# Cross-attention, gated token mixing and a top-two mixture of experts

A Trainium2 kernel in raw Bass, and a series of changes to it. Each change is traced through the code, then its result is given.

Each engine runs its own program inside one block, and named semaphores order the programs. The expert stage sorts token rows into `SLOT_TILES` slot tiles of 128 rows. Tile 0 is built on chip by `early_features(0)` from the one-hot `late_at[0]`, and every tile, tile 0 included for its `slot_meta` column, is gathered by Pool from the DRAM `table` into six `slot_sb` buffers. For each tile TensorE turns the rows and computes the two hidden halves, ScalarE applies `ACT.Silu`, VectorE multiplies the halves, and `project` gives the output that `weigh_output` scales by `slot_meta`. All tiles but the last two are stored by indirect DMA into `planes`, and those two are added in PSUM by `spread_late`.

## The inputs

The reference program's inputs, by name, type and shape:

~~~text
x: float32 [32, 32, 128]
ctx_1024: float32 [32, 257, 128]
L0_xattn_wq: float32 [128, 128]
L0_xattn_bq: float32 [128]
L0_xattn_wk: float32 [128, 128]
L0_xattn_bk: float32 [128]
L0_xattn_wv: float32 [128, 128]
L0_xattn_bv: float32 [128]
L0_xattn_wo: float32 [128, 128]
L0_xattn_bo: float32 [128]
L0_attn_WA: float32 [128, 128]
L0_attn_WB: float32 [128, 128]
L0_attn_WAf: float32 [128, 128]
L0_attn_WBf: float32 [128, 128]
L0_attn_w1: float32 [1, 128]
L0_attn_w2: float32 [1, 128]
L0_attn_b: float32 [1]
L0_attn_Wc: float32 [1, 128]
L0_ffn_gate_kernel: float32 [128, 8]
L0_ffn_w0: float32 [8, 128, 512]
L0_ffn_w1: float32 [8, 128, 512]
L0_ffn_wo: float32 [8, 512, 128]
~~~

## The kernel

This version passes the check below. Parts that the changes do not touch are left out, as marked.

~~~python
from contextlib import ExitStack
import concourse.bass as bass
from concourse import mybir
F32 = mybir.dt.float32
F32R = mybir.dt.float32r
BF16 = mybir.dt.bfloat16
F16 = mybir.dt.float16
I32 = mybir.dt.int32
U32 = mybir.dt.uint32
ALU = mybir.AluOpType
ACT = mybir.ActivationFunctionType
AX = mybir.AxisListType
B, SQ, D = 32, 32, 128
SKV = 257
KEYS = 256
H, HD = 16, 8
G, J = 4, 4
TOK = B * SQ
NT = TOK // 128
BPT = 128 // SQ
E, F, FC = 8, 512, 4
HALF = TOK // 2
HT = NT // 2
TOPK = 2
SLOT_TILES = (TOPK * TOK + E * 127) // 128
SLOT_BUFS = 6
Y_BUFS = 4
LATE = 2
STORED = SLOT_TILES - LATE
TABLE_ROWS = TOPK * TOK
ROW = D + 2
EPS = 1e-5
Q_SCALE = float(HD) ** -0.5
W_Q, W_K, W_V, W_O, W_B, W_BF = (slice(n * D, (n + 1) * D) for n in range(6))
V_BQ, V_BK, V_BV, V_W1, V_W2, V_B = (slice(n, n + 1) for n in range(6))
KV_BUFS, CTX_BUFS = 4, 3
EARLY = 1
FAR = 4096
GROUPS = ((0, 3), (3, 6), (6, 8))
HEAD_GROUPS = ((0, 1), (1, 4), (4, 6), (6, 8))
LATE_TILES = (4, 8)
def build(nc, x, ctx_keys, ctx_last, weights, mix_back, vectors, rows, gate, w01, wo, out):
    with ExitStack() as stack:
        def sb(name, shape, dt=F32):
            return stack.enter_context(nc.sbuf_tensor(name, shape, dt))
        def sem(name):
            return stack.enter_context(nc.semaphore(name))
        x_tok = sb("x_tok", [128, NT, D])
        x1_tok = sb("x1_tok", [128, NT, D])
# ... lines 50 to 109 left out
        n_tiles = sb("n_tiles", [128, E])
        first_tile = sb("first_tile", [128, E])
        end_tile = sb("end_tile", [128, E])
        pick_rank = sb("pick_rank", [128, TOPK, NT, E])
        rank_of = sb("rank_of", [128, TOPK, NT])
        rank_at = sb("rank_at", [128, TOPK, NT], U32)
        rank_tile = sb("rank_tile", [128, TOPK, NT], U32)
        first_of = sb("first_of", [128, TOPK, NT])
        slot_tile = sb("slot_tile", [128, TOPK, NT])
        slot_in_tile = sb("slot_in_tile", [128, TOPK, NT])
        early_rank = sb("early_rank", [128, NT, EARLY])
        far_slot_nos = sb("far_slot_nos", [128, 128])
        seven_less = sb("seven_less", [128, E])
        overflow = sb("overflow", [128, TOPK, NT])
        row_back = sb("row_back", [128, TOPK, NT])
        slot_nos = sb("slot_nos", [128, 128], F16)
        in_tile = sb("in_tile", [128, TOPK * NT, SLOT_TILES], F16)
        row_in_tile = sb("row_in_tile", [128, TOPK * NT, SLOT_TILES], F16)
        at_slot = sb("at_slot", [128, TOPK * NT, 128], F16)
        slot_row = sb("slot_row", [128, SLOT_TILES], U32)
        tile_after = sb("tile_after", [1, SLOT_TILES, E])
        tile_expert_f = sb("tile_expert_f", [1, SLOT_TILES])
        tile_expert = sb("tile_expert", [1, SLOT_TILES], I32)
        rows_tok = sb("rows_tok", [128, NT, TOPK, ROW])
        empty_row = sb("empty_row", [128, ROW])
        w01_sb = sb("w01_sb", [128, E, 2, F])
        wo_sb = sb("wo_sb", [128, E, FC, D])
        table_loader = sb("table_loader", [128, 1])
        slot_sb = [sb(f"slot_sb{n}", [128, ROW]) for n in range(SLOT_BUFS)]
        slot_meta = sb("slot_meta", [128, SLOT_TILES, 2])
        slot_ft = [sb(f"slot_ft{n}", [128, 128]) for n in range(2)]
        silu_sb = [sb(f"silu_sb{n}", [128, F]) for n in range(2)]
        w01_now = [sb(f"w01_now{n}", [128, 2, F]) for n in range(2)]
# ... lines 143 to 147 left out
        late_token = [sb(f"late_token{n}", [128, 1]) for n in range(LATE)]
        late_at = [z_ft[:, 0:TOK].rearrange("p (t r) -> p t r", r=128), sb("late_at1", [128, NT, 128])[:]]
        out_sb = norm_tok
        zero_rows = sb("zero_rows", [128, D])
        planes = nc.dram_tensor("planes", (TOPK * TOK, D), F32).ap()
        table = nc.dram_tensor("table", (TABLE_ROWS + 1, ROW), F32).ap()
        bank = [stack.enter_context(nc.psum_tensor(f"bank{n}", [128, 512], F32)) for n in range(8)]
# ... lines 155 to 173 left out
        masks_ready, scales_ready, scale_rows_ready, spread_done, spread_read, att_ready = (
            sem(n) for n in ("masks_ready", "scales_ready", "scale_rows_ready", "spread_done", "spread_read", "att_ready"))
        slot_turned, slot_ft_ready, gate_half_done, up_half_done, silu_ready, hid_ready = (
            sem(n) for n in ("slot_turned", "slot_ft_ready", "gate_half_done", "up_half_done",
                             "silu_ready", "hid_ready"))
        meta_kept = sem("meta_kept")
# ... lines 180 to 183 left out
        pool_step, dve_step = sem("pool_step"), sem("dve_step")
        consts_ready, xbo_ready, blocks_ready = (
            sem(n) for n in ("consts_ready", "xbo_ready", "blocks_ready"))
        ctx_first_in = sem("ctx_first_in")
        head_var, head_shift, late_normed, head_turned, head_ft_ready, head_q_done, head_q_ready = (
# ... lines 189 to 194 left out
            [sem(f"{name}{g}") for g in range(len(GROUPS))]
            for name in ("normed", "norm_turned", "norm_ft_ready", "z_ready", "edges_ready"))
        kl_done, kl_ready, wo_done = sem("kl_done"), sem("kl_ready"), sem("wo_done")
        mix_in, mix_ready, vectors_done, mixed_done, gamma_ready, u_x1_ready = (
            sem(n) for n in ("mix_in", "mix_ready", "vectors_done", "mixed_done", "gamma_ready", "u_x1_ready"))
        last_rows_ready = sem("last_rows_ready")
        logits_done, top_ready, top_w_ready, chosen_ready, ranks_done = (
            sem(n) for n in ("logits_done", "top_ready", "top_w_ready", "chosen_ready", "ranks_done"))
        empty_ready, twin_ready, tile_expert_ready, x2_ready = (
            sem(n) for n in ("empty_ready", "twin_ready", "tile_expert_ready", "x2_ready"))
        row_in_tile_ready, at_slot_ready, slot_row_done, slot_row_ready = (
            sem(n) for n in ("row_in_tile_ready", "at_slot_ready", "slot_row_done", "slot_row_ready"))
        early_rank_ready = sem("early_rank_ready")
        early_at_ready = [sem(f"early_at_ready{n}") for n in range(EARLY)]
        block = stack.enter_context(nc.Block())
        def tile(t):
            return slice(t * 128, (t + 1) * 128)
        def half(n):
            return slice(n * HALF, (n + 1) * HALF)
        def half_tiles(n):
            return slice(n * HT, (n + 1) * HT)
        def group(g):
            return range(*GROUPS[g])
        def group_tiles(g):
            return slice(*GROUPS[g])
        def group_tokens(g):
            return slice(128 * GROUPS[g][0], 128 * GROUPS[g][1])
        def group_batches(g):
            return slice(BPT * GROUPS[g][0], BPT * GROUPS[g][1])
        def group_columns(g):
            return slice(0, 128 * len(group(g)))
# ... lines 226 to 229 left out
        def z_batches(g):
            return z_ft[:, group_tokens(g)].rearrange("p (b q) -> p b q", q=SQ)
        def mixed(g, t):
            return mixed_bank[g][:, (D + 1) * t:(D + 1) * (t + 1)]
        def y_stores(s):
            return 16 * (s // Y_BUFS + 1)
        def late_step(b):
            i = LATE_TILES[0] + (b - 1) // 2
            if b < 1 or i >= LATE_TILES[1]:
                return None, None
            return ("turn", "queries")[(b - 1) % 2], i
        def slot_loads(s):
            return 16 * (s // SLOT_BUFS + 1)
        @block.sync
        def _(sp):
# ... lines 245 to 268 left out
            for g in range(len(GROUPS)):
                for c in range(TOPK):
# ... lines 271 to 274 left out
                    sp.dma_start(table[TOK * c + tokens.start:TOK * c + tokens.stop, :].rearrange("(t p) r -> p t r", p=128),
                                 rows_tok[:, group_tiles(g), c, :]).then_inc(table_stored, 16)
            for s in range(STORED - Y_BUFS, STORED):
                sp.wait_ge(y_stored[s % Y_BUFS], y_stores(s))
# ... lines 279 to 289 left out
        def _(pool):
            steps = [0]
            def own(ins):
                steps[0] += 1
                ins.then_inc(pool_step, 1)
                pool.wait_ge(pool_step, steps[0])
# ... lines 296 to 312 left out
            def late_normalise(i):
                pool.tensor_scalar(norm_tok[:, i, :], x_tok[:, i, :], mean_var[:, i, 0:1], rstd[:, i:i + 1],
                                   ALU.subtract, ALU.mult).then_inc(late_normed, 1)
            own(pool.memset(minus_half[:], -0.5))
            own(pool.memset(ident[:], 0.0))
            pool.affine_select(out=ident[:], in_=ident[:], compare_op=ALU.not_equal, fill=1.0, base=0,
                               pattern=[[-1, 128]], channel_multiplier=1).then_inc(consts_ready, 1)
            own(pool.memset(head_block[:], 1.0))
            own(pool.affine_select(out=head_block[:], in_=head_block[:], compare_op=ALU.is_ge, fill=0.0,
# ... lines 322 to 326 left out
            def expert_constants():
# ... lines 328 to 332 left out
                pool.iota(expert_no[:], [[1, E]], base=0, channel_multiplier=0,
                          allow_small_or_imprecise_dtypes=True).then_inc(consts_ready, 1)
                pool.memset(zero_rows[:], 0.0).then_inc(zero_ready, 1)
                own(pool.memset(empty_row[:], 0.0))
                pool.memset(empty_row[:, D + 1:ROW], float(TOPK * TOK)).then_inc(empty_ready, 1)
                pool.iota(rows_tok[:, :, :, D + 1], [[1, NT], [TOK, TOPK]], base=0, channel_multiplier=NT,
                          allow_small_or_imprecise_dtypes=True).then_inc(consts_ready, 1)
                pool.iota(token_no[:], [[1, NT], [NT, 128]], base=0, channel_multiplier=0,
                          allow_small_or_imprecise_dtypes=True).then_inc(token_no_ready, 1)
                pool.iota(tile_starts[:], [[128, E]], base=0, channel_multiplier=0,
                          allow_small_or_imprecise_dtypes=True).then_inc(consts_ready, 1)
                pool.iota(tile_no[:], [[1, SLOT_TILES]], base=0, channel_multiplier=0,
                          allow_small_or_imprecise_dtypes=True).then_inc(consts_ready, 1)
                pool.iota(row_back[:], [[-TOK, TOPK], [-128, NT]], base=TABLE_ROWS, channel_multiplier=-1,
                          allow_small_or_imprecise_dtypes=True).then_inc(consts_ready, 1)
                pool.iota(far_slot_nos[:], [[1, 128]], base=-FAR, channel_multiplier=0,
                          allow_small_or_imprecise_dtypes=True).then_inc(consts_ready, 1)
                pool.iota(seven_less[:], [[-1, E]], base=E - 1, channel_multiplier=0,
                          allow_small_or_imprecise_dtypes=True).then_inc(consts_ready, 1)
                pool.iota(slot_nos[:], [[1, 128]], base=0, channel_multiplier=0,
                          allow_small_or_imprecise_dtypes=True).then_inc(consts_ready, 1)
                pool.memset(ones[:], 1.0).then_inc(consts_ready, 1)
                own(pool.memset(before[:], 1.0))
                own(pool.memset(expert_before[:], 1.0))
                pool.affine_select(out=before[:], in_=before[:], compare_op=ALU.is_gt, fill=0.0, base=0,
                                   pattern=[[1, 128]], channel_multiplier=-1).then_inc(consts_ready, 1)
                pool.affine_select(out=expert_before[:], in_=expert_before[:], compare_op=ALU.is_gt, fill=0.0,
                                   base=0, pattern=[[1, E], [-1, E]], channel_multiplier=0).then_inc(consts_ready, 1)
            def mix_constants(m):
                if m == 0:
                    pool.memset(z_ft[:], 0.0).then_inc(mix_ready, 1)
                    pool.tensor_copy(end_sb[:, 0:D], ident[:])
                    pool.tensor_copy(end_sb[:, D:D + 1], vec_sb[:, V_W2]).then_inc(mix_ready, 1)
                elif m == 1:
                    pool.memset(first_ft[:], 0.0)
                    pool.tensor_tensor(mix_sb[:, 0, 0:D], w_sb[:, W_B], ident[:], ALU.subtract).then_inc(mix_ready, 1)
                else:
                    pool.memset(end_ft[:], 0.0)
                    pool.tensor_copy(mix_sb[:, 1, 0:D], w_sb[:, W_BF]).then_inc(mix_ready, 1)
            def residual(i):
                pool.wait_ge(row_in, 16)
                pool.wait_ge(x_in[min(i, 1)], 16)
                pool.tensor_tensor(x1_tok[:, i, :], x_tok[:, i, :], row_sb[:, 0, :], ALU.add).then_inc(xbo_ready, 1)
            def last_key(b):
                if b >= KV_BUFS:
                    pool.wait_ge(scores_done, G * (b - KV_BUFS + 1))
                pool.tensor_copy(kv_sb[b % KV_BUFS][:, 0, KEYS:SKV], k_last[:, b:b + 1]).then_inc(k_last_ready, 1)
            def queries(i):
                if i >= 2:
                    pool.wait_ge(scores_done, G * BPT * (i - 1))
                if i < LATE_TILES[0]:
                    pool.wait_ge(head_q_ready, 1)
                else:
                    pool.wait_ge(late_q_ready, i - LATE_TILES[0] + 1)
                shape = [128, BPT, J, SQ]
# ... lines 388 to 391 left out
            def keep_last(b):
                pool.wait_ge(probs_ready, G * (b + 1))
                pool.tensor_copy(sum_last[:, 1, b, :], p_sb[b % 2][:, :, KEYS]).then_inc(last_kept, 1)
            def add_heads(b):
                pool.wait_ge(o_masked_ready, b + 1)
                m, h = o_masked[b % 2], o_half[b % 2]
                pool.tensor_tensor(h[:], m[:, 0:2, :], m[:, 2:4, :], ALU.add).then_inc(o_half_ready, 1)
                pool.wait_ge(o_half_ready, b + 1)
                pool.tensor_tensor(o_ft[:, SQ * b:SQ * (b + 1)], h[:, 0, :], h[:, 1, :], ALU.add).then_inc(o_added, 1)
# ... lines 401 to 414 left out
            for b in range(B + 2):
                if b + 2 < B:
                    last_key(b + 2)
                if 1 <= b <= B:
                    keep_last(b - 1)
                if b % BPT == 1 and b + BPT < B:
                    queries(b // BPT + 1)
                if b == B:
                    spread_scales(NT - 1)
                if b >= 2:
                    add_heads(b - 2)
                if b % BPT == 1 and BPT < b < B:
                    spread_scales(b // BPT - 1)
                if b in (0, 3):
                    head_inverse_roots(2 + b // 3)
                if b < 2 * (NT - LATE_TILES[0]) and b % 2 == 0:
                    late_normalise(LATE_TILES[0] + b // 2)
                if b % BPT == 2 and 2 <= b // BPT < 5:
                    mix_constants(b // BPT - 2)
                if b % BPT in (0, 3) and 2 <= b // BPT < 6:
                    residual(2 * (b // BPT - 2) + b % BPT // 3)
            inverse_roots(1)
# ... lines 437 to 443 left out
            for g in range(len(GROUPS)):
                t = group_tiles(g)
                pool.wait_ge(normed[g], 2)
                pool.tensor_copy(rows_tok[:, t, 1, 0:D], rows_tok[:, t, 0, 0:D]).then_inc(twin_ready, 1)
            def gather(s):
                pool.indirect_dma_start(slot_sb[s % SLOT_BUFS][:], None, table,
                                        bass.IndirectOffsetOnAxis(slot_row[:, s:s + 1], 0)
                                        ).then_inc(slot_in[s % SLOT_BUFS], 16)
            pool.wait_ge(early_rank_ready, 1)
            for t in range(NT):
                pool.tensor_scalar(late_at[0][:, t, :], far_slot_nos[:], early_rank[:, t, 0:1], None, ALU.is_equal
                                   ).then_inc(early_at_ready[0], 1)
            pool.wait_ge(table_stored, 16 * (TOPK * len(GROUPS) + 1))
            pool.wait_ge(slot_row_ready, 1)
            for s in range(SLOT_BUFS):
                gather(s)
            last_row = pool.to_reg(TOPK * TOK - 1)
            pool.wait_ge(planes_cleared, 16 * TOPK)
            for s in range(STORED):
                pool.wait_ge(y_ready, s + 1)
                pool.indirect_dma_start(
                    planes, bass.IndirectOffsetOnAxis(y_row[s % Y_BUFS][:], 0), y_sb[s % Y_BUFS][:], None,
                    bounds_check=last_row, oob_is_err=False).then_inc(y_stored[s % Y_BUFS], 16)
                if s + SLOT_BUFS < SLOT_TILES:
                    pool.wait_ge(slot_turned, s + 1)
                    pool.wait_ge(meta_kept, s + 1)
                    gather(s + SLOT_BUFS)
            for n in range(2):
                t = half_tiles(n)
# ... lines 473 to 477 left out
        def _(act):
            def normalise(nth, g, src, dst):
                act.wait_ge(shift_ready, 2 * (nth - 1) + g + 1)
                for t in group(g):
                    last = act.activation(dst[:, t, :], src[:, t, :], ACT.Identity, scale=rstd[:, t:t + 1],
                                          bias=shift[:, t:t + 1])
                last.then_inc(normed[g], 1)
            def shifted_features(g):
                act.wait_ge(norm_turned[g], 1)
                act.wait_ge(mix_ready, 4)
                u = turn1_bank[g][:, group_columns(g)].rearrange("p (b q) -> p b q", q=SQ)
                act.activation(z_batches(g)[:, :, 1:SQ], u[:, :, 1:SQ], ACT.Copy).then_inc(z_ready[g], 1)
                act.activation(end_ft[:, group_batches(g), SQ - 1:SQ], u[:, :, SQ - 1:SQ], ACT.Copy)
                act.activation(first_ft[:, group_batches(g), 0:1], u[:, :, 0:1], ACT.Copy).then_inc(edges_ready[g], 1)
            def gates(g):
                act.wait_ge(mixed_done, g + 1)
                columns = mixed_bank[g][:, 0:(D + 1) * len(group(g))].rearrange("p (t c) -> p t c", c=D + 1)[:, :, D]
                act.activation(gamma[:, group_tiles(g)], columns, ACT.Sigmoid, bias=vec_sb[:, V_B]).then_inc(gamma_ready, 1)
            def features(g):
                act.wait_ge(norm_turned[g], 2)
                act.activation(norm_ft[:, group_tokens(g)], turn2_bank[g][:, group_columns(g)], ACT.Copy
                               ).then_inc(norm_ft_ready[g], 1)
# ... lines 500 to 504 left out
            def head_normalise(n):
                act.wait_ge(head_shift, n + 1)
                for t in range(*HEAD_GROUPS[n]):
                    last = act.activation(norm_tok[:, t, :], x_tok[:, t, :], ACT.Identity, scale=rstd[:, t:t + 1],
                                          bias=shift[:, t:t + 1])
                last.then_inc(head_normed[n], 1)
            def head_features(n, src):
                act.wait_ge(head_turned, n + 1)
                t = slice(128 * HEAD_GROUPS[n][0], 128 * HEAD_GROUPS[n][1])
                act.activation(norm_ft[:, t], src, ACT.Copy).then_inc(head_ft_ready, 1)
            head_normalise(0)
            head_features(0, pt_bank[0][:, 0:128])
            act.wait_ge(vec_in, 16)
            act.wait_ge(kl_done, 1)
            act.activation(k_last[:], s_bank[0][:, 0:B], ACT.Identity, bias=vec_sb[:, V_BK])
            act.activation(v_last[:], s_bank[0][:, B:2 * B], ACT.Copy).then_inc(kl_ready, 1)
            def softmax(b):
                if b >= 2:
                    act.wait_ge(pt_done, 2 * (b - 1))
                    act.wait_ge(last_kept, b - 1)
                for g in range(G):
                    act.wait_ge(max_ready, G * b + g + 1)
                    act.activation(p_sb[b % 2][:, g, :], s_bank[g][:, 0:SKV], ACT.Exp, bias=neg_max[b % 2][:, g:g + 1],
                                   accum_out=sum_last[:, 0, b, g:g + 1]).then_inc(probs_ready, 1)
            def turned(b):
                for t in range(2):
                    act.wait_ge(pt_done, 2 * b + t + 1)
                    if b >= 2:
                        act.wait_ge(pv_done, b - 1)
                    act.activation(pt_sb[b % 2][:, t, :], pt_bank[t][:], ACT.Copy).then_inc((pt0_ready, pt1_ready)[t], 1)
            head_normalise(1)
            for b in range(B + 1):
# ... lines 537 to 548 left out
            gates(1)
            normalise(2, 0, x2_tok, rows_tok[:, :, 0, 0:D])
            gates(2)
            features(0)
            normalise(2, 1, x2_tok, rows_tok[:, :, 0, 0:D])
            features(1)
            for g in range(len(GROUPS)):
                act.wait_ge(top_ready, g + 1)
                for c in range(TOPK):
                    act.activation(rows_tok[:, group_tiles(g), c, D], top_d[:, group_tiles(g)], ACT.Sigmoid,
                                   scale=1.0 - 2.0 * c).then_inc(top_w_ready, 1)
            act.activation(table_loader[:], minus_half[:, 0:1], ACT.Silu)
            def slot_features(s):
                act.wait_ge(slot_turned, s + 1)
                if s >= 2:
                    act.wait_ge(up_half_done, s - 1)
                act.activation(slot_ft[s % 2][:], bank[7][:, 0:128], ACT.Copy).then_inc(slot_ft_ready, 1)
            def gate_weights(s):
                expert = act.value_load(tile_expert[0:1, s:s + 1], min_val=0, max_val=E - 1)
                act.wait_ge(gate_half_done, s - 1)
                act.activation(w01_now[s % 2][:, 0, :], w01_sb[:, bass.ds(expert, 1), 0, :].rearrange("p e f -> p (e f)"),
                               ACT.Copy).then_inc(gate_w_ready, 1)
            slot_features(0)
            act.wait_ge(expert_in, 32 * E)
            act.wait_ge(tile_expert_ready, 1)
            for s in range(SLOT_TILES):
                if s + 1 < SLOT_TILES:
                    slot_features(s + 1)
                act.wait_ge(gate_half_done, s + 1)
                if s >= 2:
                    act.wait_ge(hid_ready, s - 1)
                act.activation(silu_sb[s % 2][:], bank[s % 2][:], ACT.Silu).then_inc(silu_ready, 1)
                if E <= s + 1 < SLOT_TILES:
                    gate_weights(s + 1)
        @block.tensor
        def _(pe):
            def keep_clock_up(products, free_bank):
                for _ in range(products):
                    pe.matmul(free_bank[:], ident[:], w_sb[:, 0:512], start=True, stop=True)
            def turn(nth, g, src, dst):
                pe.wait_ge(normed[g], nth)
                for n, t in enumerate(group(g)):
                    last = pe.transpose(dst[:, tile(n)], src[:, t, :], ident[:])
                last.then_inc(norm_turned[g], 1)
            def keep_warm(products):
                for _ in range(products):
                    pe.matmul(bank[3][:, 0:128], ident[:], ident[:], start=True, stop=True)
            def head_turn(n, dst):
                pe.wait_ge(head_normed[n], 1)
                first = HEAD_GROUPS[n][0]
                for t in range(*HEAD_GROUPS[n]):
                    last = pe.transpose(dst[:, tile(t - first)], norm_tok[:, t, :], ident[:])
                last.then_inc(head_turned, 1)
            def head_queries(n, dst):
                pe.wait_ge(head_ft_ready, n + 1)
                t = slice(128 * HEAD_GROUPS[n][0], 128 * HEAD_GROUPS[n][1])
                pe.matmul(dst, w_sb[:, W_Q], norm_ft[:, t], start=True, stop=True).then_inc(head_q_done, 1)
# ... lines 606 to 672 left out
            def output_product(g):
                pe.wait_ge(att_ready, GROUPS[g][1])
                for n, t in enumerate(group(g)):
                    last = pe.matmul(wo_bank[g][:, tile(n)], att_ft[:, tile(t)], w_sb[:, W_O], start=True, stop=True)
                last.then_inc(wo_done, 1)
            def mix_vectors():
                pe.wait_ge(mix_in, 16)
                pe.matmul(bank[6][:, 384:385], mix_back_sb[:, 0, :], vec_sb[:, V_W1], start=True, stop=True)
                pe.matmul(bank[6][:, 385:386], mix_back_sb[:, 1, :], vec_sb[:, V_W2], start=True, stop=True
                          ).then_inc(vectors_done, 1)
# ... lines 683 to 699 left out
            def logits(g):
                pe.wait_ge(norm_ft_ready[g], 1)
                for n, t in enumerate(group(g)):
                    last = pe.matmul(logits_bank[g][:, E * n:E * (n + 1)], norm_ft[:, tile(t)], gate_sb[:],
                                     start=True, stop=True)
                last.then_inc(logits_done, 1)
            pe.wait_ge(consts_ready, 1)
            keep_warm(10)
            head_turn(0, pt_bank[0])
# ... lines 709 to 719 left out
            for b in range(B):
# ... lines 721 to 729 left out
                if b >= 1:
                    weigh_values(b - 1)
                else:
                    head_queries(1, o_bank[:, 0:384])
            output_product(1)
# ... lines 735 to 747 left out
            pe.wait_ge(gate_in, 16)
            rows = rows_tok[:, :, 0, 0:D]
            turn(2, 0, rows, turn2_bank[0])
            keep_clock_up(1, bank[4])
            logits(0)
            keep_clock_up(1, bank[4])
            turn(2, 1, rows, turn2_bank[1])
            turn(2, 2, rows, turn2_bank[2])
            logits(1)
            logits(2)
            def keep_sum(n):
                pe.matmul(bank[(4, 6)[n]][:], ident[:], x2_tok[:, half_tiles(n), :].rearrange("p t d -> p (t d)"),
                          start=True, stop=False, skip_group_check=True)
            keep_sum(0)
            pe.wait_ge(chosen_ready, 1)
            pe.wait_ge(consts_ready, 12)
            for t in range(NT):
                last = pe.matmul(bank[7][:, 128:128 + E], ones[:], chosen[:, t, :], start=(t == 0),
                                 stop=(t == NT - 1))
            last.then_inc(ranks_done, 1)
            pe.matmul(ranks, before[:], chosen[:].rearrange("p t e -> p (t e)"),
                      start=True, stop=False, skip_group_check=True)
            for t in range(1, NT):
                last = pe.matmul(ranks[:, t * E:NT * E], ones[:],
                                 chosen[:, 0:NT - t, :].rearrange("p t e -> p (t e)"),
                                 start=False, stop=(t == NT - 1), skip_group_check=True)
            last.then_inc(ranks_done, 1)
            keep_sum(1)
            def early_features(s):
                for t in range(NT):
                    pe.wait_ge(early_at_ready[s], t + 1)
                    last = pe.matmul(bank[7][:, 0:128], rows_tok[:, t, 0, 0:D], late_at[s][:, t, :],
                                     start=(t == 0), stop=(t == NT - 1))
                last.then_inc(slot_turned, 1)
            def name_slots():
                pe.wait_ge(row_in_tile_ready, 1)
                for n in range(TOPK * NT):
                    if n % NT == 0:
                        pe.wait_ge(at_slot_ready, n // NT + 1)
                    last = pe.matmul(bank[5][:, 0:SLOT_TILES], at_slot[:, n, :], row_in_tile[:, n, :],
                                     start=(n == 0), stop=(n == TOPK * NT - 1))
                last.then_inc(slot_row_done, 1)
            def turn_slots(s):
                pe.wait_ge(slot_in[s % SLOT_BUFS], slot_loads(s))
                if s >= 1:
                    pe.wait_ge(slot_ft_ready, s)
                pe.transpose(bank[7][:, 0:128], slot_sb[s % SLOT_BUFS][:, 0:D], ident[:]).then_inc(slot_turned, 1)
            def half_hidden(s, m):
                if m == 0:
                    pe.wait_ge(slot_ft_ready, s + 1)
                if s >= E:
                    pe.wait_ge((gate_w_ready, up_w_ready)[m], s - E + 1)
                if s >= 2:
                    pe.wait_ge((silu_ready, hid_ready)[m], s - 1)
                weights_now = w01_sb[:, s, m, :] if s < E else w01_now[s % 2][:, m, :]
                for c in range(FC):
                    last = pe.matmul(bank[2 * m + s % 2][:, tile(c)], weights_now[:, tile(c)], slot_ft[s % 2][:],
                                     start=True, stop=True)
                last.then_inc((gate_half_done, up_half_done)[m], 1)
            def project(s):
# ... lines 808 to 810 left out
                for c in range(FC):
                    rows = wo_sb[:, s, c, :] if s < E else wo_sb[:, bass.ds(expert[s], 1), c, :].rearrange("p e d -> p (e d)")
                    last = pe.matmul(bank[5][:, 0:D], hid_ft[s % 2][:, c, :], rows,
                                     start=(c == 0), stop=(c == FC - 1))
                last.then_inc(y_done, 1)
            def spread_late(s):
                pe.wait_ge(late_at_ready, s - STORED + 1)
                pe.wait_ge(y_ready, s + 1)
                for n in range(2):
                    for t in range(HT):
                        last = pe.matmul(bank[(4, 6)[n]][:, tile(t)], late_at[s - STORED][:, HT * n + t, :],
                                         y_sb[s % Y_BUFS][:], start=False, stop=(s == SLOT_TILES - 1), skip_group_check=True)
                    last.then_inc(late_spread, 1)
            pe.wait_ge(expert_in, 32 * E)
            expert = {}
            def load_expert(s):
                expert[s] = pe.value_load(tile_expert[0:1, s:s + 1], min_val=0, max_val=E - 1)
            early_features(0)
            half_hidden(0, 0)
            name_slots()
            half_hidden(0, 1)
            turn_slots(1)
            pe.wait_ge(slot_row_ready, 1)
            for s in range(1, SLOT_TILES):
                half_hidden(s, 0)
                if s + 1 == E:
                    pe.wait_ge(tile_expert_ready, 1)
                if E <= s + 1 < SLOT_TILES:
                    load_expert(s + 1)
                if s + 1 < SLOT_TILES:
                    turn_slots(s + 1)
                half_hidden(s, 1)
                project(s - 1)
                if s > STORED:
# ... lines 845 to 848 left out
        def _(dve):
            steps = [0]
            def own(ins):
                steps[0] += 1
                ins.then_inc(dve_step, 1)
                dve.wait_ge(dve_step, steps[0])
            def row_sums(g, src):
                for t in group(g):
                    last = dve.bn_stats(stats[:, t, :], src[:, t, :])
                steps[0] += 1
                last.then_inc(dve_step, 1)
# ... lines 860 to 868 left out
            def normalise(nth, src, dst):
                dve.wait_ge(rstd_ready, nth)
                for t in group(2):
                    last = dve.tensor_scalar(dst[:, t, :], src[:, t, :], mean_var[:, t, 0:1],
                                             rstd[:, t:t + 1], ALU.subtract, ALU.mult)
                last.then_inc(normed[2], 1)
# ... lines 875 to 881 left out
            def features(g):
                dve.wait_ge(norm_turned[g], 2)
                dve.tensor_copy(norm_ft[:, group_tokens(g)], turn2_bank[g][:, group_columns(g)]).then_inc(norm_ft_ready[g], 1)
# ... lines 885 to 907 left out
            def head_query_rows():
                dve.wait_ge(head_q_done, 2)
                dve.tensor_scalar(q_ft[:, 128:512], o_bank[:, 0:384], vec_sb[:, V_BQ], Q_SCALE, ALU.add, ALU.mult
                                  ).then_inc(head_q_ready, 1)
# ... lines 912 to 917 left out
            dve.tensor_reduce(head_mask[:], head_block[:].rearrange("p (g j) -> p j g", j=J), AX.X, ALU.add
                              ).then_inc(masks_ready, 1)
            dve.wait_ge(consts_ready, 1)
            dve.tensor_reduce(query_ident[:], ident[:].rearrange("p (j q) -> p q j", q=SQ), AX.X, ALU.add
                              ).then_inc(masks_ready, 1)
# ... lines 923 to 934 left out
            def keys_values(b):
                dve.wait_ge(kv_done, b + 1)
                if b >= KV_BUFS:
                    dve.wait_ge(pv_done, b - KV_BUFS + 1)
                dve.tensor_tensor(kv_sb[b % KV_BUFS][:, :, 0:KEYS], kv_bank[:].rearrange("p (s k) -> p s k", s=2), kv_bias[:],
                                  ALU.add).then_inc(kv_ready, 1)
# ... lines 941 to 970 left out
            def scale_keys(i):
                dve.wait_ge(o_added, BPT * (i + 1))
                dve.tensor_tensor(keys_part[:], o_bank[:, 128:256], o_ft[:, tile(i)], ALU.mult).then_inc(spread_read, 1)
            def finish_tile(i):
                dve.wait_ge(spread_read, i + 1)
                dve.scalar_tensor_tensor(out=att_ft[:, tile(i)], in0=last_part[:], scalar=vec_sb[:, V_BV],
                                         in1=keys_part[:], op0=ALU.add, op1=ALU.add).then_inc(att_ready, 1)
# ... lines 978 to 984 left out
            def add_residual(g):
                dve.wait_ge(xbo_ready, GROUPS[g][1])
                dve.wait_ge(wo_done, g + 1)
                part = x1_tok[:, group_tiles(g), :].rearrange("p t d -> p (t d)")
                own(dve.tensor_tensor(part, wo_bank[g][:, group_columns(g)], part, ALU.add))
# ... lines 990 to 1036 left out
            def logits(g):
                return logits_bank[g][:, 0:len(group(g)) * E].rearrange("p (t e) -> p t e", e=E)
            def best(g):
                dve.wait_ge(logits_done, g + 1)
                for n, t in enumerate(group(g)):
                    last = dve.max(top[:, t, :], logits(g)[:, n, :])
                own(last)
                dve.tensor_tensor(top_d[:, group_tiles(g)], top[:, group_tiles(g), 0], top[:, group_tiles(g), 1],
                                  ALU.subtract).then_inc(top_ready, 1)
            def best_at(g):
                for n, t in enumerate(group(g)):
                    last = dve.max_index(top_at[:, t, :], top[:, t, :], logits(g)[:, n, :])
                return last
            for g in range(len(GROUPS)):
                mixed_rows(g)
                row_sums(g, x2_tok)
                variances(g)
            best(0)
            normalise(2, x2_tok, rows_tok[:, :, 0, 0:D])
            best_at(0)
            features(2)
            best(1)
            best(2)
            best_at(1)
            own(best_at(2))
            dve.wait_ge(consts_ready, 12)
            te = [128, NT, E]
            for c in range(TOPK):
                last = dve.tensor_tensor(pick[:, c, :, :], expert_no[:].unsqueeze(1).to_broadcast(te),
                                         top_at[:, :, c:c + 1].to_broadcast(te), ALU.is_equal)
            own(last)
            dve.tensor_tensor(chosen[:], pick[:, 0, :, :], pick[:, 1, :, :], ALU.add).then_inc(chosen_ready, 1)
            ee = [128, E, E]
            cte = [128, TOPK, NT, E]
            def later(ins):
                steps[0] += 1
                ins.then_inc(dve_step, 1)
                return steps[0]
# ... lines 1075 to 1078 left out
            picked = later(dve.tensor_tensor(pick_rank[:], pick[:], rank.unsqueeze(1).to_broadcast(cte), ALU.mult))
            dve.scalar_tensor_tensor(out=early_rank[:], in0=chosen[:, :, 0:EARLY], scalar=-float(FAR), in1=rank[:, :, 0:EARLY],
                                     op0=ALU.mult, op1=ALU.add).then_inc(early_rank_ready, 1)
            dve.wait_ge(dve_step, squared)
            counted = later(dve.tensor_reduce(n_tiles[:], square[:, :, 1:E], AX.X, ALU.add))
# ... lines 1084 to 1129 left out
            dve.tensor_scalar(tile_expert[:], tile_expert_f[:], float(E - 1), None, ALU.min
                              ).then_inc(tile_expert_ready, 1)
            def keep_meta(s):
                dve.wait_ge(slot_in[s % SLOT_BUFS], slot_loads(s))
                dve.tensor_copy(slot_meta[:, s, :], slot_sb[s % SLOT_BUFS][:, D:ROW]).then_inc(meta_kept, 1)
            def up_weights(s):
                expert = dve.value_load(tile_expert[0:1, s:s + 1], min_val=0, max_val=E - 1)
                dve.wait_ge(up_half_done, s - 1)
                dve.tensor_copy(w01_now[s % 2][:, 1, :], w01_sb[:, bass.ds(expert, 1), 1, :].rearrange("p e f -> p (e f)")
                                ).then_inc(up_w_ready, 1)
            def place_late(s):
                n = s - STORED
                dve.wait_ge(meta_kept, s + 1)
                own(dve.tensor_scalar(late_token[n][:], slot_meta[:, s, 1:2], float(TOK), -float(TOK), ALU.is_ge, ALU.mult))
                own(dve.tensor_tensor(late_token[n][:], late_token[n][:], slot_meta[:, s, 1:2], ALU.add))
                dve.wait_ge(token_no_ready, 1)
                dve.wait_ge(slot_ft_ready, EARLY)
                dve.tensor_scalar(late_at[n], token_no[:], late_token[n][:], None, ALU.is_equal).then_inc(late_at_ready, 1)
            def weigh_output(s):
                dve.wait_ge(y_done, s + 1)
                dve.wait_ge(meta_kept, s + 1)
                if s >= Y_BUFS:
                    dve.wait_ge(y_stored[s % Y_BUFS], y_stores(s - Y_BUFS))
                if s < STORED:
                    dve.tensor_copy(y_row[s % Y_BUFS][:], slot_meta[:, s, 1:2])
                dve.tensor_scalar(y_sb[s % Y_BUFS][:], bank[5][:, 0:D], slot_meta[:, s, 0:1], None,
                                  ALU.mult).then_inc(y_ready, 1)
            dve.wait_ge(expert_in, 32 * E)
            dve.wait_ge(tile_expert_ready, 1)
            for s in range(SLOT_TILES):
                if EARLY <= s < SLOT_TILES - 1:
                    keep_meta(s + 1)
                if E <= s + 1 < SLOT_TILES:
                    up_weights(s + 1)
                dve.wait_ge(silu_ready, s + 1)
                dve.wait_ge(up_half_done, s + 1)
                if s >= 2:
                    dve.wait_ge(y_done, s - 1)
                dve.tensor_tensor(hid_ft[s % 2][:].rearrange("p c r -> p (c r)"), silu_sb[s % 2][:], bank[2 + s % 2][:],
                                  ALU.mult).then_inc(hid_ready, 1)
                if s == 0:
                    keep_meta(0)
                    keep_meta(1)
                if s >= 1:
                    weigh_output(s - 1)
                if STORED <= s + 1 < SLOT_TILES:
                    place_late(s + 1)
            weigh_output(SLOT_TILES - 1)
            for n in range(2):
                dve.wait_ge(late_spread, 2 * (LATE - 1) + n + 1)
                dve.wait_ge(planes_added, n + 1)
                dve.tensor_tensor(out_sb[:, half_tiles(n), :].rearrange("p t d -> p (t d)"), bank[(4, 6)[n]][:],
                                  planes_sb[1][:, half_tiles(n), :].rearrange("p t d -> p (t d)"), ALU.add
                                  ).then_inc(sum_ready, 1)
def kernel(**inputs):
    import numpy as np
    import concourse.bacc as bacc
    from concourse.bass_utils import run_bass_kernel_spmd
# ... lines 1188 to 1205 left out
    args = [nc.dram_tensor(name, v.shape, mybir.dt.from_np(v.dtype), kind="ExternalInput").ap()
            for name, v in arrays.items()]
    out = nc.dram_tensor("out", (TOK, D), F32, kind="ExternalOutput").ap()
# ... lines 1209 to 1212 left out
~~~

## The check

Each version is built for the chip and then run in the instruction-level simulator with its race detector on. The run must end, and the outputs must be finite and agree with the reference within bounds. A version can fail by a data race (a PSUM bank conflict among them), a semaphore race, a deadlock, NaN or inf, wrong values, a read of memory that it has not written, or a refusal by the build. The simulator fills memory that was never written with NaN and refuses most reads of bytes that still belong to an earlier tile.

## Change 1, to the kernel above

~~~diff
--- before.py
+++ after.py
@@ -34,7 +34,7 @@
 W_Q, W_K, W_V, W_O, W_B, W_BF = (slice(n * D, (n + 1) * D) for n in range(6))
 V_BQ, V_BK, V_BV, V_W1, V_W2, V_B = (slice(n, n + 1) for n in range(6))
 KV_BUFS, CTX_BUFS = 4, 3
-EARLY = 1
+EARLY = 2
 FAR = 4096
 GROUPS = ((0, 3), (3, 6), (6, 8))
 HEAD_GROUPS = ((0, 1), (1, 4), (4, 6), (6, 8))
@@ -119,6 +119,7 @@
         slot_in_tile = sb("slot_in_tile", [128, TOPK, NT])
         early_rank = sb("early_rank", [128, NT, EARLY])
         far_slot_nos = sb("far_slot_nos", [128, 128])
+        one_col = sb("one_col", [128, 1])
         seven_less = sb("seven_less", [128, E])
         overflow = sb("overflow", [128, TOPK, NT])
         row_back = sb("row_back", [128, TOPK, NT])
@@ -204,7 +205,7 @@
             sem(n) for n in ("empty_ready", "twin_ready", "tile_expert_ready", "x2_ready"))
         row_in_tile_ready, at_slot_ready, slot_row_done, slot_row_ready = (
             sem(n) for n in ("row_in_tile_ready", "at_slot_ready", "slot_row_done", "slot_row_ready"))
-        early_rank_ready = sem("early_rank_ready")
+        early_rank_ready, apart_ready = (sem(n) for n in ("early_rank_ready", "apart_ready"))
         early_at_ready = [sem(f"early_at_ready{n}") for n in range(EARLY)]
         block = stack.enter_context(nc.Block())
         def tile(t):
@@ -455,7 +456,7 @@
                                    ).then_inc(early_at_ready[0], 1)
             pool.wait_ge(table_stored, 16 * (TOPK * len(GROUPS) + 1))
             pool.wait_ge(slot_row_ready, 1)
-            for s in range(SLOT_BUFS):
+            for s in (0, 2, 1, 3, 4, 5):
                 gather(s)
             last_row = pool.to_reg(TOPK * TOK - 1)
             pool.wait_ge(planes_cleared, 16 * TOPK)
@@ -558,17 +559,33 @@
                     act.activation(rows_tok[:, group_tiles(g), c, D], top_d[:, group_tiles(g)], ACT.Sigmoid,
                                    scale=1.0 - 2.0 * c).then_inc(top_w_ready, 1)
             act.activation(table_loader[:], minus_half[:, 0:1], ACT.Silu)
+            def early_apart(t):
+                act.activation(late_at[1][:, t, :], far_slot_nos[:], ACT.Abs, scale=-1.0,
+                               bias=early_rank[:, t, 1:2]).then_inc(apart_ready, 1)
+            def early_at(t):
+                act.wait_ge(apart_ready, t + 1)
+                act.activation(late_at[1][:, t, :], late_at[1][:, t, :], ACT.Relu, scale=-1.0,
+                               bias=one_col[:]).then_inc(early_at_ready[1], 1)
             def slot_features(s):
                 act.wait_ge(slot_turned, s + 1)
                 if s >= 2:
                     act.wait_ge(up_half_done, s - 1)
-                act.activation(slot_ft[s % 2][:], bank[7][:, 0:128], ACT.Copy).then_inc(slot_ft_ready, 1)
+                source = bank[1] if s == 1 else bank[7]
+                act.activation(slot_ft[s % 2][:], source[:, 0:128], ACT.Copy).then_inc(slot_ft_ready, 1)
             def gate_weights(s):
                 expert = act.value_load(tile_expert[0:1, s:s + 1], min_val=0, max_val=E - 1)
                 act.wait_ge(gate_half_done, s - 1)
                 act.activation(w01_now[s % 2][:, 0, :], w01_sb[:, bass.ds(expert, 1), 0, :].rearrange("p e f -> p (e f)"),
                                ACT.Copy).then_inc(gate_w_ready, 1)
-            slot_features(0)
+            act.wait_ge(consts_ready, 13)
+            act.wait_ge(early_rank_ready, 1)
+            early_apart(0)
+            for t in range(NT):
+                if t + 1 < NT:
+                    early_apart(t + 1)
+                early_at(t)
+                if t == 4:
+                    slot_features(0)
             act.wait_ge(expert_in, 32 * E)
             act.wait_ge(tile_expert_ready, 1)
             for s in range(SLOT_TILES):
@@ -760,7 +777,7 @@
                           start=True, stop=False, skip_group_check=True)
             keep_sum(0)
             pe.wait_ge(chosen_ready, 1)
-            pe.wait_ge(consts_ready, 12)
+            pe.wait_ge(consts_ready, 13)
             for t in range(NT):
                 last = pe.matmul(bank[7][:, 128:128 + E], ones[:], chosen[:, t, :], start=(t == 0),
                                  stop=(t == NT - 1))
@@ -776,7 +793,7 @@
             def early_features(s):
                 for t in range(NT):
                     pe.wait_ge(early_at_ready[s], t + 1)
-                    last = pe.matmul(bank[7][:, 0:128], rows_tok[:, t, 0, 0:D], late_at[s][:, t, :],
+                    last = pe.matmul((bank[7], bank[1])[s][:, 0:128], rows_tok[:, t, 0, 0:D], late_at[s][:, t, :],
                                      start=(t == 0), stop=(t == NT - 1))
                 last.then_inc(slot_turned, 1)
             def name_slots():
@@ -829,7 +846,7 @@
             half_hidden(0, 0)
             name_slots()
             half_hidden(0, 1)
-            turn_slots(1)
+            early_features(1)
             pe.wait_ge(slot_row_ready, 1)
             for s in range(1, SLOT_TILES):
                 half_hidden(s, 0)
@@ -1059,7 +1076,7 @@
             best(2)
             best_at(1)
             own(best_at(2))
-            dve.wait_ge(consts_ready, 12)
+            dve.wait_ge(consts_ready, 13)
             te = [128, NT, E]
             for c in range(TOPK):
                 last = dve.tensor_tensor(pick[:, c, :, :], expert_no[:].unsqueeze(1).to_broadcast(te),
@@ -1157,6 +1174,8 @@
             dve.wait_ge(expert_in, 32 * E)
             dve.wait_ge(tile_expert_ready, 1)
             for s in range(SLOT_TILES):
+                if s == EARLY:
+                    keep_meta(s)
                 if EARLY <= s < SLOT_TILES - 1:
                     keep_meta(s + 1)
                 if E <= s + 1 < SLOT_TILES:
@@ -1167,11 +1186,12 @@
                     dve.wait_ge(y_done, s - 1)
                 dve.tensor_tensor(hid_ft[s % 2][:].rearrange("p c r -> p (c r)"), silu_sb[s % 2][:], bank[2 + s % 2][:],
                                   ALU.mult).then_inc(hid_ready, 1)
-                if s == 0:
+                if s == 1:
                     keep_meta(0)
-                    keep_meta(1)
                 if s >= 1:
                     weigh_output(s - 1)
+                if s == 1:
+                    keep_meta(1)
                 if STORED <= s + 1 < SLOT_TILES:
                     place_late(s + 1)
             weigh_output(SLOT_TILES - 1)
~~~

The change builds slot tile 1 from `late_at[1]` through `bank[1]`, declares `one_col` as a bias, raises the `consts_ready` waits to 13 and moves the `keep_meta` calls. Two things are to be checked: whether `one_col` is written and `consts_ready` reaches 13 before `early_at` runs, and whether `meta_kept` counts each `slot_meta` column before `weigh_output` reads it.

The printed Pool lines raise `consts_ready` for `ident`, for the eight iotas `expert_no`, `rows_tok`, `tile_starts`, `tile_no`, `row_back`, `far_slot_nos`, `seven_less` and `slot_nos`, for `ones`, and for `before` and `expert_before`. That is twelve, the number the kernel above waits for. The diff raises the waits for 12 on DVE and PE to 13, adds a wait for 13 on ScalarE, and adds no increment. It declares `one_col` without a write, a second fault that `early_at` would meet only behind the ScalarE wait.

For `meta_kept`, trip 1 keeps column 0 before `weigh_output(0)` and then column 1. Trip 2 keeps 2 and 3, and each later trip up to 21 keeps s + 1, so `weigh_output(s - 1)` finds its column counted. That place holds.

DVE stops at `dve.wait_ge(consts_ready, 13)` with the count at 12, so `chosen_ready` and `early_rank_ready` stay 0. PE stops at `pe.wait_ge(chosen_ready, 1)`. Pool, which raises `consts_ready`, stops at `pool.wait_ge(early_rank_ready, 1)`. DVE waits for a thirteenth increment that no engine makes, and Pool and PE wait for DVE, so nothing moves again.

Verdict: it deadlocks.

Result: the version deadlocked.

~~~text
DeadlockException: Deadlock detected!
simulate(): machine quiescent with 25 timeline(s) still parked — deadlock:
  core 0 I-109: parked on SemWait { wait: SyncWait { sync_type: semaphore, id: 119, ant_name: Some("y_stored1"), wait_mode: sem_ge_imm, wait_value: Some(80), wait_reg: None }, receive_overhead_ns: 0 }
  core 0 I-1277: parked on SemWait { wait: SyncWait { sync_type: semaphore, id: 169, ant_name: Some("consts_ready"), wait_mode: sem_ge_imm, wait_value: Some(13), wait_reg: None }, receive_overhead_ns: 4 }
  core 0 I-3090: parked on SemWait { wait: SyncWait { sync_type: semaphore, id: 216, ant_name: Some("chosen_ready"), wait_mode: sem_ge_imm, wait_value: Some(1), wait_reg: None }, receive_overhead_ns: 12 }
[cut]
~~~

## Change 2, to the kernel above

~~~diff
--- before.py
+++ after.py
@@ -34,7 +34,7 @@
 W_Q, W_K, W_V, W_O, W_B, W_BF = (slice(n * D, (n + 1) * D) for n in range(6))
 V_BQ, V_BK, V_BV, V_W1, V_W2, V_B = (slice(n, n + 1) for n in range(6))
 KV_BUFS, CTX_BUFS = 4, 3
-EARLY = 1
+EARLY = 2
 FAR = 4096
 GROUPS = ((0, 3), (3, 6), (6, 8))
 HEAD_GROUPS = ((0, 1), (1, 4), (4, 6), (6, 8))
~~~

The change sets `EARLY` to 2 and leaves every line that uses the constant as it was. Two things are to be checked: whether `keep_meta` still runs once for every slot tile, so that `slot_meta` and `meta_kept` are complete for their readers, and whether the wider `early_rank` still gives the Pool loop the right column for `late_at[0]`.

`SLOT_TILES` is (2048 + 1016) // 128 = 23. In trip 0 VectorE calls `keep_meta(0)` and `keep_meta(1)`. The guard `if EARLY <= s < SLOT_TILES - 1:` now opens at s = 2, so `keep_meta(s + 1)` covers columns 3 to 22. Column 2, which belonged to trip 1, has no call, and the calls number 22. In trip 3 `weigh_output(2)` waits for `meta_kept` at 3, while columns 0, 1, 3 and 4 have been kept. The wait passes on the wrong columns, and `dve.tensor_copy(y_row[s % Y_BUFS][:], slot_meta[:, s, 1:2])` reads column 2 unwritten.

`early_rank` is now `[128, NT, 2]`, and its writer takes `chosen[:, :, 0:EARLY]` and `rank[:, :, 0:EARLY]` at the same width. Pool still reads `early_rank[:, t, 0:1]`, which is expert 0, so `late_at[0]` is right.

The short count is a second fault: in trip 20 `place_late(21)` waits for 22 when only 21 calls precede it. Trip 3 is reached first, so the unwritten column is what breaks.

Verdict: it reads memory that it has not written, or goes out of bounds.

Result: the version read memory that it had not written, or went out of bounds.

~~~text
RuntimeError: Attempt to read data for sbuf tensor slot_meta (id: 113) accessed memory that's uninitialized
~~~

## Change 3, to the kernel above

This one passes the check and is taken as given; later changes start from it.

~~~diff
--- before.py
+++ after.py
@@ -119,6 +119,7 @@
         slot_in_tile = sb("slot_in_tile", [128, TOPK, NT])
         early_rank = sb("early_rank", [128, NT, EARLY])
         far_slot_nos = sb("far_slot_nos", [128, 128])
+        one_col = sb("one_col", [128, 1])
         seven_less = sb("seven_less", [128, E])
         overflow = sb("overflow", [128, TOPK, NT])
         row_back = sb("row_back", [128, TOPK, NT])
@@ -204,7 +205,7 @@
             sem(n) for n in ("empty_ready", "twin_ready", "tile_expert_ready", "x2_ready"))
         row_in_tile_ready, at_slot_ready, slot_row_done, slot_row_ready = (
             sem(n) for n in ("row_in_tile_ready", "at_slot_ready", "slot_row_done", "slot_row_ready"))
-        early_rank_ready = sem("early_rank_ready")
+        early_rank_ready, apart_ready = (sem(n) for n in ("early_rank_ready", "apart_ready"))
         early_at_ready = [sem(f"early_at_ready{n}") for n in range(EARLY)]
         block = stack.enter_context(nc.Block())
         def tile(t):
@@ -349,6 +350,7 @@
                           allow_small_or_imprecise_dtypes=True).then_inc(consts_ready, 1)
                 pool.iota(seven_less[:], [[-1, E]], base=E - 1, channel_multiplier=0,
                           allow_small_or_imprecise_dtypes=True).then_inc(consts_ready, 1)
+                pool.memset(one_col[:], 1.0).then_inc(consts_ready, 1)
                 pool.iota(slot_nos[:], [[1, 128]], base=0, channel_multiplier=0,
                           allow_small_or_imprecise_dtypes=True).then_inc(consts_ready, 1)
                 pool.memset(ones[:], 1.0).then_inc(consts_ready, 1)
@@ -776,7 +778,7 @@
             def early_features(s):
                 for t in range(NT):
                     pe.wait_ge(early_at_ready[s], t + 1)
-                    last = pe.matmul(bank[7][:, 0:128], rows_tok[:, t, 0, 0:D], late_at[s][:, t, :],
+                    last = pe.matmul((bank[7], bank[1])[s][:, 0:128], rows_tok[:, t, 0, 0:D], late_at[s][:, t, :],
                                      start=(t == 0), stop=(t == NT - 1))
                 last.then_inc(slot_turned, 1)
             def name_slots():
~~~

## Change 4, on top of change 3

~~~diff
--- before.py
+++ after.py
@@ -34,7 +34,7 @@
 W_Q, W_K, W_V, W_O, W_B, W_BF = (slice(n * D, (n + 1) * D) for n in range(6))
 V_BQ, V_BK, V_BV, V_W1, V_W2, V_B = (slice(n, n + 1) for n in range(6))
 KV_BUFS, CTX_BUFS = 4, 3
-EARLY = 1
+EARLY = 2
 FAR = 4096
 GROUPS = ((0, 3), (3, 6), (6, 8))
 HEAD_GROUPS = ((0, 1), (1, 4), (4, 6), (6, 8))
@@ -457,7 +457,7 @@
                                    ).then_inc(early_at_ready[0], 1)
             pool.wait_ge(table_stored, 16 * (TOPK * len(GROUPS) + 1))
             pool.wait_ge(slot_row_ready, 1)
-            for s in range(SLOT_BUFS):
+            for s in (0, 2, 1, 3, 4, 5):
                 gather(s)
             last_row = pool.to_reg(TOPK * TOK - 1)
             pool.wait_ge(planes_cleared, 16 * TOPK)
@@ -560,6 +560,13 @@
                     act.activation(rows_tok[:, group_tiles(g), c, D], top_d[:, group_tiles(g)], ACT.Sigmoid,
                                    scale=1.0 - 2.0 * c).then_inc(top_w_ready, 1)
             act.activation(table_loader[:], minus_half[:, 0:1], ACT.Silu)
+            def early_apart(t):
+                act.activation(late_at[1][:, t, :], far_slot_nos[:], ACT.Abs, scale=-1.0,
+                               bias=early_rank[:, t, 1:2]).then_inc(apart_ready, 1)
+            def early_at(t):
+                act.wait_ge(apart_ready, t + 1)
+                act.activation(late_at[1][:, t, :], late_at[1][:, t, :], ACT.Relu, scale=-1.0,
+                               bias=one_col[:]).then_inc(early_at_ready[1], 1)
             def slot_features(s):
                 act.wait_ge(slot_turned, s + 1)
                 if s >= 2:
@@ -570,7 +577,15 @@
                 act.wait_ge(gate_half_done, s - 1)
                 act.activation(w01_now[s % 2][:, 0, :], w01_sb[:, bass.ds(expert, 1), 0, :].rearrange("p e f -> p (e f)"),
                                ACT.Copy).then_inc(gate_w_ready, 1)
-            slot_features(0)
+            act.wait_ge(consts_ready, 13)
+            act.wait_ge(early_rank_ready, 1)
+            early_apart(0)
+            for t in range(NT):
+                if t + 1 < NT:
+                    early_apart(t + 1)
+                early_at(t)
+                if t == 4:
+                    slot_features(0)
             act.wait_ge(expert_in, 32 * E)
             act.wait_ge(tile_expert_ready, 1)
             for s in range(SLOT_TILES):
@@ -762,7 +777,7 @@
                           start=True, stop=False, skip_group_check=True)
             keep_sum(0)
             pe.wait_ge(chosen_ready, 1)
-            pe.wait_ge(consts_ready, 12)
+            pe.wait_ge(consts_ready, 13)
             for t in range(NT):
                 last = pe.matmul(bank[7][:, 128:128 + E], ones[:], chosen[:, t, :], start=(t == 0),
                                  stop=(t == NT - 1))
@@ -831,7 +846,7 @@
             half_hidden(0, 0)
             name_slots()
             half_hidden(0, 1)
-            turn_slots(1)
+            early_features(1)
             pe.wait_ge(slot_row_ready, 1)
             for s in range(1, SLOT_TILES):
                 half_hidden(s, 0)
@@ -1061,7 +1076,7 @@
             best(2)
             best_at(1)
             own(best_at(2))
-            dve.wait_ge(consts_ready, 12)
+            dve.wait_ge(consts_ready, 13)
             te = [128, NT, E]
             for c in range(TOPK):
                 last = dve.tensor_tensor(pick[:, c, :, :], expert_no[:].unsqueeze(1).to_broadcast(te),
@@ -1159,6 +1174,8 @@
             dve.wait_ge(expert_in, 32 * E)
             dve.wait_ge(tile_expert_ready, 1)
             for s in range(SLOT_TILES):
+                if s == EARLY:
+                    keep_meta(s)
                 if EARLY <= s < SLOT_TILES - 1:
                     keep_meta(s + 1)
                 if E <= s + 1 < SLOT_TILES:
@@ -1169,11 +1186,12 @@
                     dve.wait_ge(y_done, s - 1)
                 dve.tensor_tensor(hid_ft[s % 2][:].rearrange("p c r -> p (c r)"), silu_sb[s % 2][:], bank[2 + s % 2][:],
                                   ALU.mult).then_inc(hid_ready, 1)
-                if s == 0:
+                if s == 1:
                     keep_meta(0)
-                    keep_meta(1)
                 if s >= 1:
                     weigh_output(s - 1)
+                if s == 1:
+                    keep_meta(1)
                 if STORED <= s + 1 < SLOT_TILES:
                     place_late(s + 1)
             weigh_output(SLOT_TILES - 1)
~~~

The change sets `EARLY` to 2, has ScalarE build `late_at[1]`, replaces `turn_slots(1)` with `early_features(1)`, and reorders the gathers and `keep_meta` calls. Two things are to be checked: whether each `slot_meta` column is written, and counted in `meta_kept`, before `weigh_output` reads it, and whether `slot_features(1)` reads the bank that `early_features(1)` writes.

In trip 1 VectorE calls `keep_meta(0)`, then `weigh_output(0)`, which waits for `meta_kept` at 1, then `keep_meta(1)`. Trip 2 calls `keep_meta(2)` through `if s == EARLY:` and `keep_meta(3)`, and trips 3 to 21 call `keep_meta(s + 1)`. In trips 2 to 21, s + 2 columns are kept in index order before `weigh_output(s - 1)` waits for s. All 23 columns are written and counted in time.

`early_features(1)` takes `(bank[7], bank[1])[s]` with s = 1, so tile 1's features land in `bank[1]`. `slot_features` is not changed by the diff and copies `bank[7][:, 0:128]` for every s. When `slot_turned` reaches 2, that region holds what `early_features(0)` left there, since `turn_slots(2)` writes it only after `slot_ft_ready` reaches 2.

So `slot_ft[1]` receives tile 0's rows. `half_hidden(1, 0)` overwrites `bank[1]` unread and applies expert 1's weights to expert 0's rows. `weigh_output(1)` scales the product by tile 1's weights and aims it at tile 1's rows. Every wait is met, and those tokens get wrong finite values.

Verdict: it gives wrong values.

Result: the version gave wrong values.

~~~text
output 0 (32, 32, 128): relative error 8.425e-02 (under 2e-2 is asked for); farthest at (0, 31, 73): 4.946961402893066 for 2.7532825469970703
~~~
